# A change to a kernel

A Trainium2 kernel in raw Bass. Each change is traced through the code before it is run; then its result is given, and at the end why.

## The inputs

From the reference program:

~~~python
kernel_name = 'mk_sandwich_d1_jaxref_r8_de2e92'
_drawn_inputs = setup_inputs
def setup_inputs(seed: int=0):
    np.random.seed(seed)
    _w = jnp.asarray
    def _L0_attn_setup():
        import jax, jax.numpy as jnp
        import numpy as np
        DIM = 128
        HEADS = 16
        DIM_HEAD = 64
        SCALE = DIM_HEAD ** (-0.5)
        def _split_heads(t):
            b, n, _ = t.shape
            return t.reshape(b, n, HEADS, DIM_HEAD).transpose(0, 2, 1, 3)
        key = jax.random.key(seed)
        ks = jax.random.split(key, 7)
        init = lambda k, shape: jax.random.normal(k, shape, dtype=jnp.float32) * shape[0] ** (-0.5)
        return {'x': jax.random.normal(ks[0], (4, 512, DIM), dtype=jnp.float32), 'Wq': init(ks[1], (DIM, HEADS * DIM_HEAD)), 'Wk': init(ks[2], (DIM, HEADS * DIM_HEAD)), 'Wv': init(ks[3], (DIM, HEADS * DIM_HEAD)), 'Wg': init(ks[4], (DIM, HEADS * DIM_HEAD)), 'bg': jnp.zeros((HEADS * DIM_HEAD,), dtype=jnp.float32), 'Wo': init(ks[5], (HEADS * DIM_HEAD, DIM))}
    _L0_attn_in = _L0_attn_setup()
    def _L0_ffn_setup():
        import jax, jax.numpy as jnp
        import numpy as np
        DIM = 128
        def _reference_tuple_inner(x, W_r, W_k, W_v, mu_r, mu_k):
            B, T, C = x.shape
            x_prev = jnp.concatenate([jnp.zeros((B, 1, C), x.dtype), x[:, :-1, :]], axis=1)
            xr = mu_r * x + (1.0 - mu_r) * x_prev
            xk = mu_k * x + (1.0 - mu_k) * x_prev
            r = jax.nn.sigmoid(jnp.einsum('btc,dc->btd', xr, W_r))
            k = jnp.einsum('btc,dc->btd', xk, W_k)
            k_act = jnp.square(jax.nn.relu(k))
            out = r * jnp.einsum('btc,dc->btd', k_act, W_v)
            new_state = x[:, -1, :]
            return (out, new_state)
        key = jax.random.key(seed)
        ks = jax.random.split(key, 6)
        B, T, C = (8, 256, DIM)
        x = jax.random.normal(ks[0], (B, T, C), dtype=jnp.float32)
        s = 1.0 / np.sqrt(C)
        W_r = jax.random.uniform(ks[1], (C, C), jnp.float32, -s, s)
        W_k = jax.random.uniform(ks[2], (C, C), jnp.float32, -s, s)
        W_v = jax.random.uniform(ks[3], (C, C), jnp.float32, -s, s)
        mu_r = jax.random.uniform(ks[4], (C,), jnp.float32)
        mu_k = jax.random.uniform(ks[5], (C,), jnp.float32)
        return {'x': x, 'W_r': W_r, 'W_k': W_k, 'W_v': W_v, 'mu_r': mu_r, 'mu_k': mu_k}
    _L0_ffn_in = _L0_ffn_setup()
    _d = {'L0_attn_x': _L0_attn_in['x'], 'L0_attn_Wq': _L0_attn_in['Wq'], 'L0_attn_Wk': _L0_attn_in['Wk'], 'L0_attn_Wv': _L0_attn_in['Wv'], 'L0_attn_Wg': _L0_attn_in['Wg'], 'L0_attn_bg': _L0_attn_in['bg'], 'L0_attn_Wo': _L0_attn_in['Wo'], 'L0_ffn_W_r': _L0_ffn_in['W_r'], 'L0_ffn_W_k': _L0_ffn_in['W_k'], 'L0_ffn_W_v': _L0_ffn_in['W_v'], 'L0_ffn_mu_r': _L0_ffn_in['mu_r'], 'L0_ffn_mu_k': _L0_ffn_in['mu_k']}
    _x0 = _d['L0_attn_x']
    _d['L0_attn_x'] = jax.random.normal(jax.random.fold_in(jax.random.key(seed), 1), (8, 512, 128), dtype=_x0.dtype)
    del _x0
    return _d
def setup_inputs(seed=0):
    import zlib
    import numpy as np
    out = dict(_drawn_inputs(seed))
    spreads = {'L0_attn_bg': (0.0, 0.329)}
    factors = {}
    for name, (base, spread) in spreads.items():
        noise = np.random.default_rng([zlib.crc32(name.encode()), seed]).standard_normal(out[name].shape)
        drawn = base * np.exp(spread * noise) if base else spread * noise
        out[name] = jnp.asarray(drawn.astype(out[name].dtype))
    for name, factor in factors.items():
        out[name] = (out[name] * factor).astype(out[name].dtype)
    return out
~~~

## The kernel

This version passes the check below. Parts that the changes do not touch are left out, as marked.

~~~python
from contextlib import ExitStack
import numpy as np
import concourse.bass as bass
from concourse import mybir
F32 = mybir.dt.float32
# ... lines 6 to 11 stand in the diff
HD = H * D
NT = T // P
NC = HD // P
# ... lines 15 to 26 left out
def constants():
    ident = np.eye(P)
    sel = np.zeros((P, NC, P))
# ... lines 30 to 42 left out
def sandwich(nc, x, Wq, Wk, Wv, Wg, bg, Wo, W_r, W_k, W_v, mu_r, mu_k, consts, fill, out):
    with ExitStack() as ctx:
        def sb(name, shape, dt=F32):
            return ctx.enter_context(nc.sbuf_tensor(name, shape, dt))
        def sem(name):
            return ctx.enter_context(nc.semaphore(name))
        bank = [ctx.enter_context(nc.psum_tensor(f"bank{i}", [P, HALF], F32)) for i in range(8)]
        ybank = bank[0:4]
        abank = bank[4:6]
        dbank = bank[6]
# ... lines 53 to 58 left out
        sel_f = cst[:, P:P + NC * P]
        denmask = cst[:, P + NC * P:P + NC * P + NC * DW]
        ones_row = cst[:, P + NC * P + NC * DW:]
        sel = sb("sel", [P, NC, P], F32R)
        w_hi = {n: sb(f"whi_{n}", [P, HD], F32R) for n in "kqgo"}
        w_lo = {n: sb(f"wlo_{n}", [P, HD], F32R) for n in "kqgo"}
        wv_aug = sb("wv_aug", [P, H, KVW])
        wm_raw = sb("wm_raw", [P, 3, C])
# ... lines 67 to 73 stand in the diff
        xn_hi, xn_lo = sb("xn_hi", [P, NT, C], F32R), sb("xn_lo", [P, NT, C], F32R)
        xt_hi = [sb(f"xt_hi{i}", [P, T], F32R) for i in range(2)]
        xt_lo = [sb(f"xt_lo{i}", [P, T], F32R) for i in range(2)]
# ... lines 77 to 86 left out
        zt_f, zt_hi = sb("zt_f", [P, NT, 4, 4]), sb("zt_hi", [P, NT, 4, 4], F32R)
        zt = sb("zt", [P, NT, 4, DW])
        tail = sb("tail", [P, 8, T])
# ... lines 90 to 100 stand in the diff
        nmr2, nmr3 = sb("nmr2", [P, NT]), sb("nmr3", [P, NT])
        x2t = sb("x2t", [P, T + 1])
        k_relu, k_act, mix_t = sb("k_relu", [P, T]), sb("k_act", [P, T]), sb("mix_t", [P, T])
        n3, y_out = sb("n3", [P, NT, C]), sb("y_out", [P, NT, C])
        power = sb("power", [P, NT])
        minus1 = sb("minus1", [P, 1])
        ld_w = {n: sem(f"ld_w{n}") for n in "kqgvo"}
        ld_fill, ld_ident, ld_cst, ld_mix = sem("ld_fill"), sem("ld_ident"), sem("ld_cst"), sem("ld_mix")
        ld_x, ld_res, st_out = sem("ld_x"), sem("ld_res"), sem("st_out")
        fills, w_cent, w_hi_ready, w_lo_ready = sem("fills"), sem("w_cent"), sem("w_hi_ready"), sem("w_lo_ready")
        wk_hi_ready, wk_lo_ready = sem("wk_hi_ready"), sem("wk_lo_ready")
        sel_ready, wv_ready, wm_tr, wm_ready = sem("sel_ready"), sem("wv_ready"), sem("wm_tr"), sem("wm_ready")
        st0, var0, rs0, xn_ready = sem("st0"), sem("var0"), sem("rs0"), sem("xn_ready")
        xnhi_ready, xnlo_ready, xt_tr = sem("xnhi_ready"), sem("xnlo_ready"), sem("xt_tr")
        xthi_ready, xtlo_ready = sem("xthi_ready"), sem("xtlo_ready")
        yk_ready, yq_ready, yg_ready, zb_ready = sem("yk_ready"), sem("yq_ready"), sem("yg_ready"), sem("zb_ready")
        ek_ready, eq_ready, th_ready = sem("ek_ready"), sem("eq_ready"), sem("th_ready")
        k_ready, khi_ready, klo_ready, k_used = sem("k_ready"), sem("khi_ready"), sem("klo_ready"), sem("k_used")
        q_ready, ktx_ready, ktv_ready, kv_ready = sem("q_ready"), sem("ktx_ready"), sem("ktv_ready"), sem("kv_ready")
        ksum_ready, den_ready, den_out, den_tr = sem("ksum_ready"), sem("den_ready"), sem("den_out"), sem("den_tr")
        zt_step, zt_ready, z_tr = sem("zt_step"), sem("zt_ready"), sem("z_tr")
# ... lines 122 to 128 stand in the diff
        rt_ready, relu_ready, kact_ready = sem("rt_ready"), sem("relu_ready"), sem("kact_ready")
        mv_ready, mix_ready, mix_tr, st3, var3 = sem("mv_ready"), sem("mix_ready"), sem("mix_tr"), sem("st3"), sem("var3")
# ... lines 131 to 137 stand in the diff
        def need(eng, s, b, per, n):
            if isinstance(b, int) and b * per + n <= 0:
                return
            eng.wait_ge(s, b * per + n)
        def tiles(h):
            return slice(NT // 2 * h, NT // 2 * (h + 1))
        def tokens(h):
            return slice(T // 2 * h, T // 2 * (h + 1))
        x_v = x.rearrange("b (t p) c -> b p t c", p=P)
# ... lines 147 to 149 left out
        def _(sp):
            def load_centred(n, w):
                for rows in (slice(0, 112), slice(112, C - 1)):
                    last_row = w[C - 1:C, :].to_broadcast([rows.stop - rows.start, HD])
                    sp.dma_start(w_f[n][rows, :], w[rows, :]).then_inc(ld_w[n], 16)
                    sp.dma_start(w_last[n][rows, :], last_row).then_inc(ld_w[n], 16)
            sp.dma_start(x_in[:, :, :], x_v[0]).then_inc(ld_x, 16)
# ... lines 157 to 159 left out
            sp.dma_start(w_f["g"][C - 1:C, :], bg.rearrange("(a n) -> a n", a=1)).then_inc(ld_w["g"], 16)
            load_centred("v", Wv)
            sp.dma_start(wo_f.rearrange("p (j n) -> p j n", j=NC),
                         Wo.rearrange("(j p) n -> p j n", p=P)).then_inc(ld_w["o"], 16)
            for n, w in enumerate((W_r, W_k, W_v)):
# ... lines 165 to 186 stand in the diff
            sp.wait_ge(st_out, 16 * (B + 1))
        @block.tensor
        def _(pe):
# ... lines 190 to 197 left out
            def transpose_x(b):
                need(pe, xn_ready, b, NT, NT)
                need(pe, kv_ready, b, 2, 0)
                if isinstance(b, int) and b == 0:
                    pe.wait_ge(ld_ident, 16)
                transposes(abank[0], lambda t: xn[:, t, :]).then_inc(xt_tr, 1)
            def project_k(b, par, i):
                t, half = i // 2, i % 2
                first = isinstance(b, int) and b == 0
# ... lines 207 to 218 left out
                rows = slice(P * t, P * t + P)
# ... lines 220 to 276 left out
            def broadcast_z(b, c, banks):
# ... lines 278 to 283 left out
                pe.matmul(banks[c % 2][:, :], sel[:, c, :], z[:, :], start=True, stop=True).then_inc(zb_ready, 1)
            def numerators(b, p, banks):
                if not isinstance(b, int):
                    pe.sem_inc(num_begun, 1)
                for row in range(2):
                    for col in range(2):
                        j = 2 * p + col
                        rows = slice(D * row, D * row + D)
                        mm = pe.matmul(banks[row][D * col:D * col + D, :], kv[rows, j, :], q[rows, j, :],
                                       start=True, stop=True, tile_position=(D * row, D * col),
                                       skip_group_check=True)
# ... lines 295 to 301 stand in the diff
                split_matmul(dbank[:, :], w_hi["o"][:, rows], w_lo["o"][:, rows],
                             o_hi[:, c % RING, :], o_lo[:, c % RING, :],
                             start=c == 0, stop=c == NC - 1).then_inc(o_used, 1)
            def tail_attn(b):
                need(pe, at_ready, b, 1, 1)
                transposes(dbank, lambda t: attn_t[:, P * t:P * t + P]).then_inc(attn_tr, 1)
            def tail_x2(b):
                need(pe, x2n_ready, b, NT, NT)
                need(pe, n3_ready, b, NT, 0)
# ... lines 311 to 323 stand in the diff
                transposes(sbank, lambda t: mix_t[:, P * t:P * t + P]).then_inc(mix_tr, 1)
            def k_phase(b, par, one, two):
                for i in range(NK):
                    if one:
                        broadcast_z(b - 1, i, ybank[2:4])
# ... lines 329 to 336 stand in the diff
                    pe.wait_ge(w_hi_ready, 2)
                    pe.wait_ge(w_lo_ready, 1)
                for p in range(QUADS):
# ... lines 340 to 355 left out
                    if one and p > 0:
# ... lines 357 to 366 stand in the diff
                if first:
                    pe.wait_ge(w_hi_ready, 3)
                    pe.wait_ge(w_lo_ready, 2)
                for c in range(NC):
                    project_g(b, par, c)
                    if one and c < 2:
# ... lines 373 to 388 stand in the diff
                            mm = pe.transpose(sbank[:, C * n:C * n + C], wm_raw[:, n, :], ident)
                        mm.then_inc(wm_tr, 1)
                if first:
                    pe.wait_ge(wm_ready, 2)
                    pe.wait_ge(sel_ready, 1)
                    pe.wait_ge(w_hi_ready, 4)
                    pe.wait_ge(w_lo_ready, 3)
            def body(b, par, one, two, ahead):
                k_phase(b, par, one, two)
                q_phase(b, par, one, two)
                g_phase(b, par, one, two, ahead)
# ... lines 400 to 407 left out
            for p in range(QUADS):
# ... lines 409 to 418 left out
                if p == 2:
# ... lines 420 to 426 stand in the diff
                mm.then_inc(s, 1)
            def product_half(dst, n, src, h, s):
                pe.matmul(dst[:, tokens(h)], wm_t[:, n, :], src[:, tokens(h)], start=True, stop=True).then_inc(s, 1)
# ... lines 430 to 436 stand in the diff
                pe.wait_ge(last["x2n"], h + 1)
                transposes_half(last_x2[h], lambda t: x2n[:, t, :], h, last["x2_tr"])
            for h in range(2):
                pe.wait_ge(last["xk"], h + 1)
                product_half(last_k[h], 1, xk, h, last["mk"])
                pe.wait_ge(last["xr"], h + 1)
# ... lines 443 to 452 left out
        def _(act):
            def split_x(b):
                need(act, xn_ready, b, NT, NT)
                need(act, k_used, b, NK, 0)
                act.activation(xn_hi[:, :, :], xn[:, :, :], ACT.Copy).then_inc(xnhi_ready, 1)
            def split_xt(b, par):
                need(act, xt_tr, b, 1, 1)
                need(act, yg_ready, b, NC, -NC)
                act.activation(xt_hi[par][:, :], abank[0][:, :], ACT.Copy).then_inc(xthi_ready, 1)
# ... lines 462 to 485 left out
            def take_kv(b, half):
                need(act, ksum_ready, b, 2, half + 1)
                need(act, num_ready, b, QUADS, 0)
                pairs = slice(PAIRS * half, PAIRS * half + PAIRS)
                src = abank[half][:, 0:PAIRS * KVW].rearrange("p (n w) -> p n w", w=KVW)
                act.activation(kv[:, pairs, :], src[:, :, 0:D], ACT.Copy, scale=KV_SCALE).then_inc(kv_ready, 1)
            def take_z(b):
                need(act, z_tr, b, 1, 1)
                need(act, zb_ready, b, NC, 0)
                act.activation(z[:, :], ybank[2][:, :], ACT.Copy).then_inc(z_ready, 1)
# ... lines 496 to 499 left out
            def take_attn(b):
                need(act, o_used, b, NC, NC)
                need(act, attn_tr, b, 1, 0)
                act.activation(attn_t, dbank[:, :], ACT.Copy).then_inc(at_ready, 1)
            def take_x2(b):
                need(act, x2_tr, b, 1, 1)
                need(act, xk_ready, b, 1, 0)
                act.activation(x2t[:, 1:T + 1], sbank[:, :], ACT.Copy).then_inc(x2t_ready, 1)
            def take_r(b):
                need(act, mr_ready, b, 1, 1)
                need(act, mix_ready, b, 1, 0)
                act.activation(r_t, sbank[:, :], ACT.Tanh, scale=0.5).then_inc(rt_ready, 1)
            def take_k(b):
                need(act, mk_ready, b, 1, 1)
                act.activation(k_relu[:, :], sbank[:, :], ACT.Relu).then_inc(relu_ready, 1)
# ... lines 515 to 525 stand in the diff
                need(act, y_ready, b, 1, 0)
                for t in range(NT):
                    act.activation(n3[:, t, :], sbank[:, P * t:P * t + P], ACT.Identity,
                                   bias=nmr3[:, t:t + 1], scale=rstd3[:, t:t + 1]).then_inc(n3_ready, 1)
            def round_w(n, src):
                act.activation(w_hi[n][:, :], src, ACT.Copy).then_inc(w_hi_ready, 1)
            def round_wq():
                dst = w_hi["q"][:, :].rearrange("p (a t s d) -> p t a s d", a=QUADS, t=2, s=2)
# ... lines 534 to 540 stand in the diff
                        exp_k(b, 0)
                    if i < NK - 1:
                        exp_k(b, i + 1)
                    if first and i == 2:
                        act.wait_ge(w_cent, 3)
                        round_wq()
                    if first and i == 4:
# ... lines 548 to 593 stand in the diff
            act.dma_start(tail[C - 1:C, 0:6, :].rearrange("p s n -> p (s n)"),
# ... lines 595 to 611 left out
            body(B - 2, 0, True, True, True)
            body(B - 1, 1, True, True, False)
# ... lines 614 to 628 stand in the diff
                act.wait_ge(last["x2_tr"], h + 1)
                act.activation(x2t[:, T // 2 * h + 1:T // 2 * (h + 1) + 1], last_x2[h][:, tokens(h)],
                               ACT.Copy).then_inc(last["x2t"], 1)
# ... lines 632 to 637 left out
            act.wait_ge(y_ready, B - 1)
# ... lines 639 to 644 left out
        def _(dve):
            def moments(src, stats, mv, s_st, s_var, b, n=slice(0, NT)):
                count = n.stop - n.start
                steps = count + 5
                for t in range(n.start, n.stop):
                    dve.bn_stats(stats[:, t, :], src(t)).then_inc(s_st, 1)
                need(dve, s_st, b, steps, count)
                dve.tensor_tensor(mv[:, n, 2], stats[:, n, 1], stats[:, n, 4], ALU.subtract).then_inc(s_st, 1)
                dve.tensor_tensor(mv[:, n, 3], stats[:, n, 1], stats[:, n, 4], ALU.add).then_inc(s_st, 1)
                dve.scalar_tensor_tensor(mv[:, n, 4], stats[:, n, 2], C * EPS, stats[:, n, 5],
                                         ALU.add, ALU.add).then_inc(s_st, 1)
                need(dve, s_st, b, steps, count + 1)
                dve.scalar_tensor_tensor(mv[:, n, 5], mv[:, n, 2], 0.25, mv[:, n, 2],
                                         ALU.mult, ALU.mult).then_inc(s_st, 1)
                need(dve, s_st, b, steps, count + 2)
                dve.tensor_scalar(mv[:, n, 0], mv[:, n, 3], 0.5, None, ALU.mult).then_inc(s_st, 1)
                need(dve, s_st, b, steps, count + 4)
                dve.scalar_tensor_tensor(mv[:, n, 1], mv[:, n, 4], 1.0 / C, mv[:, n, 5],
                                         ALU.mult, ALU.add).then_inc(s_var, 1)
            def moments_x(b):
                need(dve, ld_x, b, 16, 16)
                need(dve, rs0, b, 1, 0)
                need(dve, xn_ready, b, NT, 0)
                moments(lambda t: x_in[:, t, :], stats0, mv0, st0, var0, b)
# ... lines 669 to 676 left out
            def rest_xt(b, par):
                need(dve, xthi_ready, b, 1, 1)
                dve.tensor_tensor(xt_lo[par][:, :], abank[0][:, :], xt_hi[par][:, :].bitcast(F32),
                                  ALU.subtract).then_inc(xtlo_ready, 1)
# ... lines 681 to 702 left out
            def take_den(b):
                need(dve, den_ready, b, 1, 1)
                need(dve, den_tr, b, 1, 0)
                dve.tensor_scalar(den[:, :], ybank[2][:, :], 1e-6, None, ALU.max).then_inc(den_out, 1)
            def reciprocals(b):
# ... lines 708 to 715 left out
                dve.tensor_tensor(zt[:, :, :, 4:8], zt_f[:, :, :, :], zt_hi[:, :, :, :].bitcast(F32),
                                  ALU.subtract).then_inc(zt_ready, 1)
            def gate_z(b, c, banks):
                need(dve, zb_ready, b, NC, c + 1)
                need(dve, th_ready, b, NC, c + 1)
                dve.scalar_tensor_tensor(th[:, c, :], th[:, c, :], 1.0, banks[c % 2][:, :],
                                         ALU.add, ALU.mult).then_inc(gz_ready, 1)
            def gate_numerator(b, c, banks):
                need(dve, gz_ready, b, NC, c + 1)
                need(dve, num_ready, b, QUADS, c // 2 + 1)
# ... lines 726 to 743 stand in the diff
                                         ALU.mult, ALU.mult).then_inc(nmr2_ready, 1)
            def shift_r(b):
                need(dve, dx_ready, b, 1, 1)
                need(dve, mr_ready, b, 1, 0)
                dve.scalar_tensor_tensor(xr, dx, mu[:, 0:1], x2t[:, 0:T],
                                         ALU.mult, ALU.add).then_inc(xr_ready, 1)
            def shift_k(b):
                need(dve, mk_ready, b, 1, 0)
                dve.scalar_tensor_tensor(xk, dx, mu[:, 1:2], x2t[:, 0:T],
                                         ALU.mult, ALU.add).then_inc(xk_ready, 1)
            def mix(b):
                need(dve, mv_ready, b, 1, 1)
                need(dve, rt_ready, b, 1, 1)
                need(dve, mix_tr, b, 1, 0)
                dve.scalar_tensor_tensor(mix_t[:, :], r_t, 1.0, sbank[:, :],
                                         ALU.add, ALU.mult).then_inc(mix_ready, 1)
# ... lines 760 to 767 left out
            def centre(dst, src, last_rows, s):
                dve.tensor_tensor(dst, src, last_rows, ALU.subtract).then_inc(s, 1)
            def rest_w(n, src, count):
                dve.wait_ge(w_hi_ready, count)
                dve.tensor_tensor(w_lo[n][:, :], src, w_hi[n][:, :].bitcast(F32), ALU.subtract).then_inc(w_lo_ready, 1)
            def rest_wq():
# ... lines 774 to 776 left out
                dve.wait_ge(w_hi_ready, 2)
# ... lines 778 to 795 stand in the diff
                    if first and i == 2:
                        rest_wq()
                    if first and i == 3:
                        dve.wait_ge(ld_w["g"], 80)
# ... lines 800 to 802 left out
                    if first and i == 5:
# ... lines 804 to 806 left out
                        dve.wait_ge(ld_w["v"], 64)
# ... lines 808 to 811 left out
            def q_phase(b, one, two, ahead):
                for p in range(QUADS):
# ... lines 814 to 853 stand in the diff
            dve.memset(power[:, :], -0.5)
            dve.memset(x2t[:, 0:1], 0.0)
            dve.memset(xn[:, :, C - 1:C], 1.0).then_inc(fills, 1)
# ... lines 857 to 860 left out
            dve.wait_ge(ld_w["k"], 64)
# ... lines 862 to 865 left out
            for half in range(2):
                cols = slice(HALF * half, HALF * half + HALF)
                dve.wait_ge(wk_hi_ready, half + 1)
                dve.tensor_tensor(w_lo["k"][:, cols], w_f["k"][:, cols], w_hi["k"][:, cols].bitcast(F32),
                                  ALU.subtract).then_inc(wk_lo_ready, 1)
            body(0, 0, False, False, True)
            body(1, 1, True, False, True)
            with dve.Fori(2, B - 2, 2) as b:
                body(b, 0, True, True, True)
                body(b + 1, 1, True, True, True)
            body(B - 2, 0, True, True, True)
# ... lines 877 to 906 stand in the diff
                moments(lambda t: last_x1[:, t, :], stats2, mv2, last["stats"], last["var"], 2 + h, tiles(h))
            offsets_mix(B - 2)
            dve.wait_ge(x2_tr, B - 1)
            for h in range(2):
                dve.wait_ge(last["rstd"], 3 + h)
                for t in range(NT)[tiles(h)]:
                    step = dve.tensor_scalar(x2n[:, t, :], last_x1[:, t, :], mv2[:, t, 0:1], rstd2[:, t:t + 1],
                                             ALU.subtract, ALU.mult)
                step.then_inc(last["x2n"], 1)
# ... lines 916 to 940 left out
                        last["stats"], last["var"], 4 + h, tiles(h))
# ... lines 942 to 952 left out
        def _(pool):
# ... lines 954 to 956 left out
            def split_x(b):
                need(pool, xnhi_ready, b, 1, 1)
                need(pool, k_used, b, NK, 0)
                pool.tensor_tensor(xn_lo[:, :, :], xn[:, :, :], xn_hi[:, :, :].bitcast(F32),
                                   ALU.subtract).then_inc(xnlo_ready, 1)
            def rest_k(b, i):
                need(pool, khi_ready, b, NK, i + 1)
                need(pool, k_used, b, NK, i + 1 - RING)
                pool.tensor_tensor(k_lo[:, i % RING, :], k[:, i % RING, :],
                                   k_hi[:, i % RING, :].bitcast(F32), ALU.subtract).then_inc(klo_ready, 1)
            def rest_o(b, c):
                need(pool, ohi_ready, b, NC, c + 1)
# ... lines 969 to 1032 stand in the diff
                    pool.wait_ge(last["var"], 2 * i + h + 1)
                    pool.tensor_tensor(rstd[:, tiles(h)], mv[:, tiles(h), 1], power[:, tiles(h)],
                                       ALU.pow).then_inc(last["rstd"], 1)
# ... lines 1036 to 1042 stand in the diff
    import concourse.bacc as _bacc
    from concourse.bass_utils import run_bass_kernel_spmd as _run
# ... lines 1045 to 1054 left out
~~~

## The check

Each version is built for the chip and then run in the instruction-level simulator with its race detector on. The run must end, and the outputs must be finite and agree with the reference within bounds. A version can fail by a data race, a semaphore race, a deadlock, NaN or inf, wrong values, a read of memory that it has not written, or a refusal by the build. The simulator fills memory that was never written with NaN and refuses most reads of bytes that still belong to an earlier tile.

## Change 1, to the kernel above

~~~diff
--- before.py
+++ after.py
@@ -6,6 +6,7 @@
 F32R = mybir.dt.float32r
 ACT = mybir.ActivationFunctionType
 ALU = mybir.AluOpType
+AX = mybir.AxisListType
 P = 128
 B, T, C = 8, 512, 128
 H, D = 16, 64
@@ -67,7 +68,7 @@
         wm_t = sb("wm_t", [P, 3, C])
         mu = sb("mu", [P, 2])
         x_in = sb("x_in", [P, NT, C])
-        x_res = sb("x_res", [P, NT, C])
+        x_res = [sb(f"x_res{i}", [P, NT, C]) for i in range(2)]
         stats0, mv0 = sb("stats0", [P, NT, 6]), sb("mv0", [P, NT, 6])
         rstd0 = sb("rstd0", [P, NT])
         xn = sb("xn", [P, NT, C])
@@ -90,11 +91,12 @@
         def rows(n):
             return tail[:, n, :].rearrange("p (t c) -> p t c", c=C)
         attn_t, dx, xr, xk, r_t = (tail[:, n, :] for n in range(5))
-        n1, x1, x2n = (rows(n) for n in range(5, 8))
+        x2n = rows(7)
         w_f = {n: tail[:, 2 * i:2 * i + 2, :].rearrange("p s n -> p (s n)") for i, n in enumerate("kqvg")}
         w_last = {n: th[:, 2 * i:2 * i + 2, :].rearrange("p s n -> p (s n)") for i, n in enumerate("kqvg")}
         wo_f = q[:, 0:2, :].rearrange("p s n -> p (s n)")
-        last_x1 = x_in
+        wo_mean = sb("wo_mean", [P, NC])
+        last_x1 = x_res[1]
         stats1, mv1, rstd1 = sb("stats1", [P, NT, 6]), sb("mv1", [P, NT, 6]), sb("rstd1", [P, NT])
         stats2, mv2, rstd2 = sb("stats2", [P, NT, 6]), sb("mv2", [P, NT, 6]), sb("rstd2", [P, NT])
         stats3, mv3, rstd3 = sb("stats3", [P, NT, 6]), sb("mv3", [P, NT, 6]), sb("rstd3", [P, NT])
@@ -122,7 +124,7 @@
         z_ready, num_ready, gz_ready, o_ready = sem("z_ready"), sem("num_ready"), sem("gz_ready"), sem("o_ready")
         num_begun = sem("num_begun")
         ohi_ready, olo_ready, o_used, at_ready = sem("ohi_ready"), sem("olo_ready"), sem("o_used"), sem("at_ready")
-        attn_tr, st1, var1, rs1, n1_ready = sem("attn_tr"), sem("st1"), sem("var1"), sem("rs1"), sem("n1_ready")
+        attn_tr, st1, var1, rs1, wo_cent = sem("attn_tr"), sem("st1"), sem("var1"), sem("rs1"), sem("wo_cent")
         x1_ready, st2, var2, rs2, x2n_ready = sem("x1_ready"), sem("st2"), sem("var2"), sem("rs2"), sem("x2n_ready")
         x2_tr, x2t_ready, dx_ready = sem("x2_tr"), sem("x2t_ready"), sem("dx_ready")
         xr_ready, xk_ready, mr_ready, mk_ready = sem("xr_ready"), sem("xk_ready"), sem("mr_ready"), sem("mk_ready")
@@ -131,7 +133,7 @@
         rs3, nmr2_ready, nmr3_ready = sem("rs3"), sem("nmr2_ready"), sem("nmr3_ready")
         n3_ready, y_ready = sem("n3_ready"), sem("y_ready")
         last = {n: sem(f"last_{n}") for n in (
-            "attn", "attn_tr", "stats", "var", "rstd", "n1", "x1", "x2n", "x2_tr", "x2t", "dx", "xr", "xk",
+            "attn", "attn_tr", "stats", "var", "rstd", "x1", "x2n", "x2_tr", "x2t", "dx", "xr", "xk",
             "mr", "mk", "r", "relu", "kact", "mv", "mix", "mix_tr", "offsets", "n3", "y")}
         last_attn, last_x2, last_k = bank[0:2], bank[2:4], bank[4:6]
         last_r, last_v, last_mix = (bank[6], bank[0]), bank[1:3], bank[3:5]
@@ -165,22 +167,24 @@
                 sp.dma_start(wm_raw[:, n, :], w).then_inc(ld_mix, 16)
             for n, m in enumerate((mu_r, mu_k)):
                 sp.dma_start(mu[:, n:n + 1], m.rearrange("(c a) -> c a", a=1)).then_inc(ld_mix, 16)
-            def body(b, one, two, ahead):
+            def body(b, par, one, two, ahead):
                 if ahead:
                     need(sp, xn_ready, b, NT, NT)
                     sp.dma_start(x_in[:, :, :], x_v[b + 1]).then_inc(ld_x, 16)
                 if one:
-                    need(sp, x1_ready, b, 1, -1)
-                    sp.dma_start(x_res[:, :, :], x_v[b - 1]).then_inc(ld_res, 16)
+                    need(sp, y_ready, b, 1, -2)
+                    sp.dma_start(x_res[1 - par][:, :, :], x_v[b - 1]).then_inc(ld_res, 16)
                 if two:
                     need(sp, y_ready, b, 1, -1)
                     sp.dma_start(out_v[b - 2], y_out[:, :, :]).then_inc(st_out, 16)
-            body(0, False, False, True)
-            body(1, True, False, True)
-            with sp.Fori(2, B - 1) as b:
-                body(b, True, True, True)
-            body(B - 1, True, True, False)
-            body(B, True, True, False)
+            body(0, 0, False, False, True)
+            body(1, 1, True, False, True)
+            with sp.Fori(2, B - 2, 2) as b:
+                body(b, 0, True, True, True)
+                body(b + 1, 1, True, True, True)
+            body(B - 2, 0, True, True, True)
+            body(B - 1, 1, True, True, False)
+            body(B, 0, True, True, False)
             for h in range(2):
                 sp.wait_ge(last["y"], h + 1)
                 sp.dma_start(out_v[B - 1][:, tiles(h), :], y_out[:, tiles(h), :]).then_inc(st_out, 16)
@@ -295,7 +299,7 @@
                 mm.then_inc(num_ready, 1)
             def project_out(b, c):
                 if c == 0:
-                    need(pe, n1_ready, b, NT, 0)
+                    need(pe, x1_ready, b, NT, 0)
                 need(pe, ohi_ready, b, NC, c + 1)
                 need(pe, olo_ready, b, NC, c + 1)
                 rows = slice(P * c, P * c + P)
@@ -311,13 +315,14 @@
                 transposes(sbank, lambda t: x2n[:, t, :]).then_inc(x2_tr, 1)
             def tail_r(b):
                 need(pe, xr_ready, b, 1, 1)
+                need(pe, relu_ready, b, 1, 1)
                 pe.matmul(sbank[:, :], wm_t[:, 0, :], xr, start=True, stop=True).then_inc(mr_ready, 1)
             def tail_k(b):
                 need(pe, xk_ready, b, 1, 1)
-                need(pe, rt_ready, b, 1, 1)
                 pe.matmul(sbank[:, :], wm_t[:, 1, :], xk, start=True, stop=True).then_inc(mk_ready, 1)
             def tail_v(b):
                 need(pe, kact_ready, b, 1, 1)
+                need(pe, rt_ready, b, 1, 1)
                 pe.matmul(sbank[:, :], wm_t[:, 2, :], k_act[:, :], start=True, stop=True).then_inc(mv_ready, 1)
             def tail_mix(b):
                 need(pe, mix_ready, b, 1, 1)
@@ -329,8 +334,6 @@
                     project_k(b, par, i)
                     if i >= A_LAG:
                         add_ktx(b, i - A_LAG)
-                    if two and i == 6:
-                        tail_x2(b - 2)
             def q_phase(b, par, one, two):
                 first = isinstance(b, int) and b == 0
                 if first:
@@ -357,10 +360,12 @@
                         project_out(b - 1, 2 * p - 2)
                         project_out(b - 1, 2 * p - 1)
                     if two and p == 0:
-                        tail_r(b - 2)
+                        tail_x2(b - 2)
                     if two and p == 1:
                         tail_k(b - 2)
                     if two and p == 2:
+                        tail_r(b - 2)
+                    if two and p == 3:
                         tail_v(b - 2)
             def g_phase(b, par, one, two, ahead):
                 first = isinstance(b, int) and b == 0
@@ -373,16 +378,16 @@
                         project_out(b - 1, NC - 2 + c)
                     if c == 1:
                         denominators(b)
-                    if two and c == 1:
+                    if ahead and c == 1:
+                        transpose_x(b + 1)
+                    if two and c == 2:
                         tail_mix(b - 2)
-                    if c == 3:
+                    if one and c == 3:
+                        tail_attn(b - 1)
+                    if c == 4:
                         transpose_den(b)
-                    if one and c == 4:
-                        tail_attn(b - 1)
-                    if c == 5:
+                    if c == 6:
                         transpose_z(b)
-                    if ahead and c == 6:
-                        transpose_x(b + 1)
                     if first and c == 2:
                         pe.wait_ge(ld_mix, 80)
                         for n in range(3):
@@ -420,7 +425,7 @@
                     tail_x2(B - 2)
             project_out(B - 1, NC - 2)
             project_out(B - 1, NC - 1)
-            tail_r(B - 2)
+            tail_k(B - 2)
             def transposes_half(dst, src, h, s):
                 for t in range(NT)[tiles(h)]:
                     mm = pe.transpose(dst[:, P * t:P * t + P], src(t), ident)
@@ -430,7 +435,7 @@
             for h in range(2):
                 pe.wait_ge(last["attn"], h + 1)
                 transposes_half(last_attn[h], lambda t: attn_t[:, P * t:P * t + P], h, last["attn_tr"])
-            tail_k(B - 2)
+            tail_r(B - 2)
             tail_v(B - 2)
             tail_mix(B - 2)
             for h in range(2):
@@ -515,11 +520,11 @@
                 need(act, relu_ready, b, 1, 1)
                 need(act, mv_ready, b, 1, 0)
                 act.activation(k_act[:, :], k_relu[:, :], ACT.Square).then_inc(kact_ready, 1)
-            def norm_x1(b):
+            def norm_x1(b, par):
                 need(act, nmr2_ready, b, 1, 1)
                 need(act, x2_tr, b, 1, 0)
                 for t in range(NT):
-                    act.activation(x2n[:, t, :], x1[:, t, :], ACT.Identity,
+                    act.activation(x2n[:, t, :], x_res[par][:, t, :], ACT.Identity,
                                    bias=nmr2[:, t:t + 1], scale=rstd2[:, t:t + 1]).then_inc(x2n_ready, 1)
             def norm3(b):
                 need(act, nmr3_ready, b, 1, 1)
@@ -534,7 +539,7 @@
                 src = w_f["q"].rearrange("p (a s t d) -> p t a s d", a=QUADS, t=2, s=2)
                 for t in range(2):
                     act.activation(dst[:, t], src[:, t], ACT.Copy).then_inc(w_hi_ready, 1)
-            def k_phase(b, one, two):
+            def k_phase(b, par, one, two):
                 first = isinstance(b, int) and b == 0
                 for i in range(NK):
                     if i == 0:
@@ -548,46 +553,46 @@
                         act.wait_ge(w_cent, 4)
                         round_w("g", w_f["g"])
                     if first and i == 6:
-                        act.wait_ge(ld_w["o"], 16)
+                        act.wait_ge(wo_cent, 2)
                         round_w("o", wo_f)
                     round_k(b, i)
-                    if two and i == 5:
-                        norm_x1(b - 2)
+                    if two and i == 6:
+                        norm_x1(b - 2, par)
             def q_phase(b, one, two):
                 for c in range(NC):
                     exp_q(b, c)
                     if one:
                         round_o(b - 1, c)
-                    if two and c == 0:
+                    if two and c == 1:
                         take_x2(b - 2)
-                    if two and c == 3:
+                    if two and c == 4:
+                        take_k(b - 2)
+                    if two and c == 6:
                         take_r(b - 2)
-                    if two and c == 5:
-                        take_k(b - 2)
             def g_phase(b, one, two, ahead, par):
                 first = isinstance(b, int) and b == 0
+                take_kv(b, 0)
+                take_kv(b, 1)
                 for c in range(NC):
                     tanh_g(b, c)
-                    if one and c == 2:
+                    if one and c == 1:
                         take_attn(b - 1)
-                    if c == 4:
-                        take_kv(b, 0)
-                        take_kv(b, 1)
-                    if c == 5:
+                    if ahead and c == 2:
+                        split_xt(b + 1, 1 - par)
+                    if ahead and c == 4:
+                        split_x(b + 1)
+                    if two and c == 7:
+                        norm3(b - 2)
+                    if c == 7:
                         take_z(b)
-                    if two and c == 6:
-                        norm3(b - 2)
                     if first and c == 2:
                         act.wait_ge(wm_tr, 1)
                         act.activation(wm_t[:, 0:2, :], sbank[:, 0:2 * C].rearrange("p (n c) -> p n c", n=2),
                                        ACT.Copy).then_inc(wm_ready, 1)
                         act.activation(wm_t[:, 2, :], sbank[:, 2 * C:3 * C], ACT.Copy,
                                        scale=0.5).then_inc(wm_ready, 1)
-                if ahead:
-                    split_xt(b + 1, 1 - par)
-                    split_x(b + 1)
             def body(b, par, one, two, ahead):
-                k_phase(b, one, two)
+                k_phase(b, par, one, two)
                 q_phase(b, one, two)
                 g_phase(b, one, two, ahead, par)
             act.dma_start(ident, consts[:, 0:P]).then_inc(ld_ident, 16)
@@ -614,15 +619,15 @@
             for c in range(NC):
                 round_o(B - 1, c)
                 if c == 3:
-                    norm_x1(B - 2)
+                    norm_x1(B - 2, 0)
                 if c == 5:
                     take_x2(B - 2)
             act.wait_ge(o_used, B * NC)
             act.wait_ge(attn_tr, B - 1)
             for h in range(2):
                 act.activation(attn_t[:, tokens(h)], dbank[:, tokens(h)], ACT.Copy).then_inc(last["attn"], 1)
+            take_k(B - 2)
             take_r(B - 2)
-            take_k(B - 2)
             norm3(B - 2)
             act.wait_ge(xk_ready, B - 1)
             for h in range(2):
@@ -726,18 +731,18 @@
                 dve.tensor_tensor(o[:, c, :], th[:, c, :], banks[c % 2][:, :], ALU.mult).then_inc(o_ready, 1)
             def moments_attn(b):
                 need(dve, attn_tr, b, 1, 1)
-                need(dve, n1_ready, b, NT, 0)
+                need(dve, x1_ready, b, NT, 0)
                 moments(lambda t: dbank[:, P * t:P * t + P], stats1, mv1, st1, var1, b)
-            def norm_attn(b):
+            def residual1(b, par):
                 need(dve, rs1, b, 1, 1)
-                need(dve, x1_ready, b, 1, 0)
+                need(dve, ld_res, b, 16, 16)
                 for t in range(NT):
-                    dve.tensor_scalar(n1[:, t, :], dbank[:, P * t:P * t + P], mv1[:, t, 0:1], rstd1[:, t:t + 1],
-                                      ALU.subtract, ALU.mult).then_inc(n1_ready, 1)
-            def moments_x1(b):
-                need(dve, x1_ready, b, 1, 1)
+                    dve.scalar_tensor_tensor(x_res[par][:, t, :], dbank[:, P * t:P * t + P], rstd1[:, t:t + 1],
+                                             x_res[par][:, t, :], ALU.mult, ALU.add).then_inc(x1_ready, 1)
+            def moments_x1(b, par):
+                need(dve, x1_ready, b, NT, NT)
                 need(dve, x2n_ready, b, NT, 0)
-                moments(lambda t: x1[:, t, :], stats2, mv2, st2, var2, b)
+                moments(lambda t: x_res[par][:, t, :], stats2, mv2, st2, var2, b)
             def offsets_x1(b):
                 need(dve, rs2, b, 1, 1)
                 dve.scalar_tensor_tensor(nmr2[:, :], mv2[:, :, 0], -1.0, rstd2[:, :],
@@ -778,18 +783,25 @@
                 for t in range(2):
                     step = dve.tensor_tensor(dst[:, t], src[:, t], hi[:, t].bitcast(F32), ALU.subtract)
                 step.then_inc(w_lo_ready, 1)
-            def k_phase(b, one, two):
+            def centre_wo():
+                dve.wait_ge(ld_w["o"], 16)
+                w = wo_f.rearrange("p (j n) -> p j n", j=NC)
+                dve.tensor_reduce(wo_mean[:, :], w, AX.X, ALU.add).then_inc(wo_cent, 1)
+                dve.wait_ge(wo_cent, 1)
+                dve.scalar_tensor_tensor(w, wo_mean[:, :].rearrange("p (j a) -> p j a", a=1).to_broadcast([P, NC, C]),
+                                         -1.0 / C, w, ALU.mult, ALU.add).then_inc(wo_cent, 1)
+            def k_phase(b, par, one, two):
                 first = isinstance(b, int) and b == 0
                 for i in range(NK):
                     if one:
                         gate_z(b - 1, i, ybank[2:4])
-                    if two and i == 0:
-                        norm_attn(b - 2)
                     elu_k(b, i)
-                    if two and i == 3:
-                        moments_x1(b - 2)
+                    if two and i == 1:
+                        moments_x1(b - 2, par)
                     if two and i == 5:
                         offsets_x1(b - 2)
+                    if first and i == 4:
+                        centre_wo()
                     if first and i == 1:
                         dve.wait_ge(ld_w["q"], 64)
                         centre(w_f["q"], w_f["q"], w_last["q"], w_cent)
@@ -814,40 +826,42 @@
                     if one:
                         gate_numerator(b - 1, 2 * p, ybank[2:4])
                         gate_numerator(b - 1, 2 * p + 1, ybank[2:4])
-                    if two and p == 0:
-                        shift_r(b - 2)
                     elu_q(b, 2 * p)
                     elu_q(b, 2 * p + 1)
-                    if two and p == 0:
-                        shift_k(b - 2)
+                    if ahead and p == 0:
+                        moments_x(b + 1)
                     if p == 1:
                         take_ktx(b, 0)
                         take_ktx(b, 1)
-                    if ahead and p == 0:
-                        moments_x(b + 1)
+                    if two and p == 1:
+                        shift_k(b - 2)
                     if p == 2:
                         take_ksum(b, 0)
                         take_ksum(b, 1)
+                    if two and p == 2:
+                        shift_r(b - 2)
                     if ahead and p == 2:
                         norm_x(b + 1)
-                    if two and p == 3:
-                        mix(b - 2)
             def g_phase(b, one, two, ahead, par):
                 first = isinstance(b, int) and b == 0
                 if two:
+                    mix(b - 2)
+                take_den(b)
+                if two:
                     moments_mix(b - 2)
-                take_den(b)
+                if ahead:
+                    rest_xt(b + 1, 1 - par)
+                if one:
+                    moments_attn(b - 1)
                 reciprocals(b)
+                if first:
+                    dve.tensor_copy(sel[:, :, :], sel_f.rearrange("p (c n) -> p c n", n=P)).then_inc(sel_ready, 1)
                 if two:
                     offsets_mix(b - 2)
-                if first:
-                    dve.tensor_copy(sel[:, :, :], sel_f.rearrange("p (c n) -> p c n", n=P)).then_inc(sel_ready, 1)
                 if one:
-                    moments_attn(b - 1)
-                if ahead:
-                    rest_xt(b + 1, 1 - par)
+                    residual1(b - 1, 1 - par)
             def body(b, par, one, two, ahead):
-                k_phase(b, one, two)
+                k_phase(b, par, one, two)
                 q_phase(b, one, two, ahead)
                 g_phase(b, one, two, ahead, par)
             dve.memset(minus1[:, :], -1.0)
@@ -877,30 +891,24 @@
             body(B - 1, 1, True, True, False)
             for c in range(NC):
                 gate_z(B - 1, c, ybank[0:2])
+                gate_numerator(B - 1, c, ybank[2:4] if c // 2 % 2 == 0 else abank)
                 if c == 0:
-                    norm_attn(B - 2)
-                gate_numerator(B - 1, c, ybank[2:4] if c // 2 % 2 == 0 else abank)
+                    moments_x1(B - 2, 0)
                 if c == 2:
-                    moments_x1(B - 2)
-                if c == 3:
                     offsets_x1(B - 2)
+            shift_k(B - 2)
             shift_r(B - 2)
-            shift_k(B - 2)
             for h in range(2):
                 dve.wait_ge(last["attn_tr"], h + 1)
                 moments(lambda t: last_attn[h][:, P * t:P * t + P], stats1, mv1, last["stats"], last["var"], h, tiles(h))
             mix(B - 2)
-            dve.wait_ge(x1_ready, B - 1)
             dve.wait_ge(ld_res, 16 * B)
             for h in range(2):
                 dve.wait_ge(last["rstd"], 1 + h)
                 for t in range(NT)[tiles(h)]:
-                    step = dve.tensor_scalar(n1[:, t, :], last_attn[h][:, P * t:P * t + P], mv1[:, t, 0:1],
-                                             rstd1[:, t:t + 1], ALU.subtract, ALU.mult)
-                step.then_inc(last["n1"], 1)
-                dve.wait_ge(last["n1"], h + 1)
-                dve.tensor_tensor(last_x1[:, tiles(h), :], n1[:, tiles(h), :], x_res[:, tiles(h), :],
-                                  ALU.add).then_inc(last["x1"], 1)
+                    step = dve.scalar_tensor_tensor(last_x1[:, t, :], last_attn[h][:, P * t:P * t + P],
+                                                    rstd1[:, t:t + 1], last_x1[:, t, :], ALU.mult, ALU.add)
+                step.then_inc(last["x1"], 1)
             moments_mix(B - 2)
             for h in range(2):
                 dve.wait_ge(last["x1"], h + 1)
@@ -969,64 +977,57 @@
                 need(pool, o_used, b, NC, c + 1 - RING)
                 pool.tensor_tensor(o_lo[:, c % RING, :], o[:, c, :],
                                    o_hi[:, c % RING, :].bitcast(F32), ALU.subtract).then_inc(olo_ready, 1)
-            def residual1(b):
-                need(pool, n1_ready, b, NT, NT)
-                need(pool, ld_res, b, 16, 16)
-                need(pool, y_ready, b, 1, 0)
-                pool.tensor_tensor(x1[:, :, :], n1[:, :, :], x_res[:, :, :], ALU.add).then_inc(x1_ready, 1)
             def difference(b):
                 need(pool, x2t_ready, b, 1, 1)
                 need(pool, xk_ready, b, 1, 0)
                 pool.tensor_tensor(dx, x2t[:, 1:T + 1], x2t[:, 0:T], ALU.subtract).then_inc(dx_ready, 1)
-            def residual2(b):
+            def residual2(b, par):
                 need(pool, n3_ready, b, NT, NT)
                 need(pool, st_out, b, 16, 0)
-                pool.tensor_tensor(y_out[:, :, :], n3[:, :, :], x1[:, :, :], ALU.add).then_inc(y_ready, 1)
+                pool.tensor_tensor(y_out[:, :, :], n3[:, :, :], x_res[par][:, :, :], ALU.add).then_inc(y_ready, 1)
             def k_phase(b, one, two):
                 for i in range(NK):
                     rest_k(b, i)
-                    if two and i == 1:
-                        residual1(b - 2)
-                    if two and i == 4:
+                    if two and i == 3:
                         rsqrt(b - 2, var2, mv2, rstd2, rs2)
             def q_phase(b, one, two, ahead):
-                if two:
-                    difference(b - 2)
                 for c in range(NC):
                     if one:
                         rest_o(b - 1, c)
-                    if ahead and c == 2:
+                    if two and c == 0:
+                        difference(b - 2)
+                    if ahead and c == 1:
                         rsqrt(b + 1, var0, mv0, rstd0, rs0)
-            def g_phase(b, one, two, ahead):
+            def g_phase(b, par, one, two, ahead):
+                if ahead:
+                    split_x(b + 1)
                 if two:
                     rsqrt(b - 2, var3, mv3, rstd3, rs3)
                 if one:
                     rsqrt(b - 1, var1, mv1, rstd1, rs1)
                 if two:
-                    residual2(b - 2)
-                if ahead:
-                    split_x(b + 1)
-            def body(b, one, two, ahead):
+                    residual2(b - 2, par)
+            def body(b, par, one, two, ahead):
                 k_phase(b, one, two)
                 q_phase(b, one, two, ahead)
-                g_phase(b, one, two, ahead)
+                g_phase(b, par, one, two, ahead)
             pool.wait_ge(fills, 1)
             rsqrt(0, var0, mv0, rstd0, rs0)
             split_x(0)
-            body(0, False, False, True)
-            body(1, True, False, True)
-            with pool.Fori(2, B - 1) as b:
-                body(b, True, True, True)
-            body(B - 1, True, True, False)
+            body(0, 0, False, False, True)
+            body(1, 1, True, False, True)
+            with pool.Fori(2, B - 2, 2) as b:
+                body(b, 0, True, True, True)
+                body(b + 1, 1, True, True, True)
+            body(B - 2, 0, True, True, True)
+            body(B - 1, 1, True, True, False)
             for c in range(NC):
                 rest_o(B - 1, c)
-                if c == 1:
-                    residual1(B - 2)
                 if c == 2:
                     rsqrt(B - 2, var2, mv2, rstd2, rs2)
                 if c == 5:
                     difference(B - 2)
-            pool.wait_ge(n1_ready, (B - 1) * NT)
+            pool.wait_ge(x1_ready, (B - 1) * NT)
             pool.wait_ge(x2n_ready, (B - 1) * NT)
             for i, (mv, rstd) in enumerate(((mv1, rstd1), (mv2, rstd2), (mv3, rstd3))):
                 for h in range(2):
@@ -1036,7 +1037,7 @@
                 if i == 0:
                     rsqrt(B - 2, var3, mv3, rstd3, rs3)
                 if i == 1:
-                    residual2(B - 2)
+                    residual2(B - 2, 0)
 _INS = ['L0_attn_x', 'L0_attn_Wq', 'L0_attn_Wk', 'L0_attn_Wv', 'L0_attn_Wg', 'L0_attn_bg', 'L0_attn_Wo',
         'L0_ffn_W_r', 'L0_ffn_W_k', 'L0_ffn_W_v', 'L0_ffn_mu_r', 'L0_ffn_mu_k']
 def kernel(**inputs):
~~~

### Trace

1. The diff, in order.
 - Adds `AX`.
 - `x_res` becomes two `[P, NT, C]` buffers.
 - The `n1` and `x1` rows go. `wo_mean` is new and `last_x1 = x_res[1]`.
 - Semaphore `n1_ready` goes and `wo_cent` comes; `last["n1"]` goes.
 - SP gets `par` and loads `x_res[1 - par]` behind `y_ready` instead of `x1_ready`.
 - PE: `project_out` waits on `x1_ready`. The `sbank` order becomes x2, k, r, v, mix. `transpose_x`, `tail_attn` and the den/z transposes move.
 - ACT: `norm_x1` reads `x_res[par]`. `take_x2`, `take_k`, `take_r`, `take_kv`, `take_attn`, `split_xt` and `norm3` move. The Wo rounding waits on `wo_cent`.
 - DVE: `residual1` replaces `norm_attn`. `centre_wo` is added. `shift_k` now comes before `shift_r`, in the body and at the end. `mix` moves to the g phase.
 - Pool: `residual1` is removed, `residual2` takes `par`, and `difference` moves behind `rest_o(b-1, 0)`.

2. `x_res` slots. SP body b loads tile b-1 into slot 1-par, which is (b-1)%2. The last reader of that slot is `residual2(b-3)`. The wait `need(sp, y_ready, b, 1, -2)` asks for y_ready >= b-2, which is exactly tile b-3 finished.
 - b=1 skips the wait, b=2 asks for 0, and b=3 asks for 1 (tile 0 done).
 - Body 8 loads tile 7 into slot 1, and `last_x1` is slot 1.
 - DVE `residual1(b-1, 1 - par)`, ACT `norm_x1(b-2, par)` and Pool `residual2(b-2, par)` all agree on the slot. The bytes are protected.

3. `ld_res` counts. The old wait, x1_ready >= b-1, implied that tile b-2's load had been consumed. Can two loads now share the semaphore in flight?
 - SP body 1 issues tile 0.
 - SP body 2 waits for xn_ready >= 12, which `norm_x(2)` supplies in DVE's q phase of body 1, and for y_ready >= 0. It then issues tile 1.
 - DVE's `ld_res >= 16` for tile 0 comes later, in `residual1(0)` in the g phase of body 1.
 - Nothing printed orders tile 1's issue after tile 0's landing. The Trainium skill's DMA page says that completion is not FIFO on an issuing engine, and that two DMAs in flight on one semaphore can fill each other's count.
 This is a real weakness. Tile 0 has a long lead in time, so whether it is reported depends on how strictly same-queue DMAs are judged.

4. `dbank`. `residual1(b-1)` reads `dbank` and bumps `x1_ready` four times. The next `project_out(b, 0)` waits for x1_ready >= 4b, so all four reads of tile b-1 precede the overwrite. `moments_attn` waits on `attn_tr` before that.

5. Centring of Wo. `centre_wo` waits for ld_w["o"] >= 16, and the reduction raises `wo_cent` to 1. The in-place update follows `wait_ge(wo_cent, 1)` and raises it to 2. ACT waits for 2 before `round_w("o", wo_f)`. The operand `[P, NC, 1]` broadcast to `[P, NC, C]` matches `w`. With mean-free Wo columns, dropping the mean subtraction in `residual1` is right.

6. G phase. ACT runs take_kv, tanh 0, tanh 1, take_attn, tanh 2, split_xt. PE runs project_g 0 and out 6, then project_g 1, out 7, `denominators`, `transpose_x`.
 - `transpose_x(b+1)` needs kv_ready >= 2(b+1), supplied by the two `take_kv` calls at the head.
 - `take_attn` needs the two projections PE issues at c = 0 and 1.
 - `split_xt` needs `xt_tr`, issued at c = 1.
 No printed cycle appears.

7. The moved `shift_k`. Its body is unchanged: `need(dve, mk_ready, b, 1, 0)`, then a read of `dx` and `x2t[:, 0:T]`. The wait `need(dve, dx_ready, b, 1, 1)` stands only in `shift_r`. Previously `shift_r(b-2)` preceded `shift_k(b-2)` on DVE, so that one wait covered both. Now `shift_k(b - 2)` stands at p == 1 and `shift_r(b - 2)` at p == 2. At the end, too, `shift_k(B - 2)` precedes `shift_r(B - 2)`. Does another wait cover `dx`?

8. Body 2, tile 0. `shift_k(0)` waits for mk_ready >= 0, which is always met. `dx` is written by Pool in `difference(0)`, after `x2t_ready >= 1`. That comes from ACT `take_x2` at c == 1, which waits for PE's `tail_x2` at p == 0.
 Just before `shift_k`, DVE runs `gate_numerator(1, 2..3)`, which waits on `gz_ready` and num_ready for quads 0 and 1. It then runs `elu_q(2, 2..3)` and `take_ktx`. Their inputs are PE matmul results and ACT exponentials.
 An indirect path from Pool would need PE to have consumed something Pool produced after `difference`. `difference` follows `rest_o(1, 0)`, so the first such product is `rest_o(1, 1)`, read by `project_out(1, 1)` at PE's p == 1 (`2 * p - 1`). The numerators that DVE waits for come from pair 1, and some PE q-phase lines are left out. No printed DVE wait up to `shift_k` asks for `o_used` or `olo_ready`.
 The rs0 wait sits in `norm_x` at p == 2, too late. No printed line therefore orders the Pool write of `dx` with DVE's read.

9. Middle trip, b = 4, tile 2. `shift_k(2)` waits for mk_ready >= 2, meaning tile 1's k matmul is done. That says nothing about `difference(2)`, so DVE may read tile 1's `dx`. `difference(2)` waits only for xk_ready >= 2, from tile 1, and may write while DVE reads. Last trip: `shift_k(6)` follows the gating loop, while Pool's `difference(6)` follows `rest_o(7, 5)`. `gate_z` and `gate_numerator` do not wait for Pool either.

10. A knock-on on `sbank`. `tail_k` dropped its rt_ready wait and now waits only for `xk_ready`. The chain from `take_x2`'s read to `xk_ready` used to pass through `dx_ready`. That link is broken, so protection of `sbank` there rests on other, indirect waits. `tail_r` waits for `relu_ready` and `tail_v` for `rt_ready`, so the other two reuses hold.

11. Weighing. The unguarded read of `dx` occurs for every tile that `shift_k` handles and no printed wait covers it. It is first met in body 2 between Pool's write and DVE's read. The shared `ld_res` count is second: it needs an unusual landing order or a strict semaphore rule. A stale `dx` could also give wrong values, but the race detector should meet the unordered pair first. The forecast is a data race on the `dx` slice of `tail`.

Verdict before the run: it fails with a data race (chance of passing: 5 in 100).

### Result

The version failed with a semaphore race.

~~~text
SemaphoreRace: DVE (I-3407) waits for semaphore $110 ld_res >= 16, which can be met by SP (I-80) (incremented it to 16) and also by SP (I-107) (incremented it to 32): on hardware the wait may pass after either.
~~~

## Trying a fix

Step 3 found this: I-80 is the tile 0 load, I-107 the tile 1 load, and `residual1(0)` makes I-3407's wait for 16. SP must wait for earlier `ld_res` loads. Steps 7 to 9 found an unguarded `dx`; `shift_k` gets its wait too.

~~~diff
--- before.py
+++ after.py
@@ -174,4 +174,5 @@
                 if one:
                     need(sp, y_ready, b, 1, -2)
+                    need(sp, ld_res, b, 16, -16)
                     sp.dma_start(x_res[1 - par][:, :, :], x_v[b - 1]).then_inc(ld_res, 16)
                 if two:
@@ -754,4 +755,5 @@
                                          ALU.mult, ALU.add).then_inc(xr_ready, 1)
             def shift_k(b):
+                need(dve, dx_ready, b, 1, 1)
                 need(dve, mk_ready, b, 1, 0)
                 dve.scalar_tensor_tensor(xk, dx, mu[:, 1:2], x2t[:, 0:T],
~~~

Body b issues its load only after the b-1 earlier ones have landed, so each later increment follows those that DVE's wait counted. `shift_k` then follows `difference` of its tile, which also restores the chain through `dx_ready` before `tail_k` reuses `sbank`. `difference` needs nothing from PE's `tail_k`, so no printed cycle appears. The risk is another fault in the many moved steps, or in a left-out line, that the first message hid. Chance of passing: 77 in 100.

The patched version passed the check.

The run confirms that SP's own `ld_res` wait satisfies the race rule; the patched version was not run on a chip. It cures the fault and gives up overlap between consecutive residual loads. "SP must wait" is too strong: one semaphore per `x_res` slot would also do, as each slot's next load waits on `y_ready` past its consumer. No run tested the `shift_k` hunk alone, so the runs do not show that it was needed. The case for it also rests in part on PE and DVE lines that are left out.

## Why change 1 failed

The rule: an increment that a wait did not count is safe when it is ordered after the wait, or after the increments that the wait counted. Tile 1's load was ordered after neither.

The passing kernel above had `need(sp, x1_ready, b, 1, -1)`. At b = 2 it asks for 1, which Pool's old `residual1(0)` gave only after its own `ld_res` wait.

By the Trainium skill's DMA page, engines finish independently, so a chip could read tile 0's slot partly unloaded.

The trace in hindsight. Step 3 found the fault and its order of events correctly. It then softened it with "Tile 0 has a long lead in time" and "depends on how strictly same-queue DMAs are judged". Step 11 ranked it second because "it needs an unusual landing order or a strict semaphore rule". Neither claim was checked. The rule asks what orders tile 1's increments, and step 3's own numbers (12 for `xn_ready`, 0 for `y_ready`) show that neither gate does. The lead in time orders nothing. With DVE's wait for tile 0 placed after the `norm_x(2)` that releases SP, the semaphore race followed before the run.

Step 2's "The bytes are protected" holds only against overwriting a slot still in use; whether the new data has landed rests on `ld_res`. Step 5's "mean-free Wo columns" should say rows: `centre_wo` reduces along `n`, so each row of Wo loses its mean over the output channels. Its conclusion stands.

The `dx` race of steps 7 to 9 was not reported, so the runs neither confirm nor refute it. Step 11's forecast that the race detector "should meet the unordered pair first" was wrong: the run ended on the semaphore race. Step 9's "waits only for xk_ready >= 2" is inexact: `difference(2)` also waits for `x2t_ready` >= 3. That wait does not order its write with DVE's read of `dx`, so the argument of step 9 is unchanged.

To carry over. When a load gains a second buffer and its gate is loosened by one tile, check whether the next load can be issued before the consumer's wait for the previous one. If it can, and nothing makes it wait for the previous load to land, one shared completion semaphore is a race even where the buffers are disjoint.
